# Expert phase: Vector-engine region merge moved one group ahead, with row indices split into a four-deep and a two-deep buffer

A Trainium2 kernel in raw Bass, reviewed for correctness before it was run.

## The reference

~~~python
import numpy as np
import jax
import jax.numpy as jnp
def _softmax(x, axis=-1):
    return jax.nn.softmax(x, axis=axis)
def _gelu(x):
    return jax.nn.gelu(x, approximate=True)
def _silu(x):
    return jax.nn.silu(x)
def _sigmoid(x):
    return jax.nn.sigmoid(x)
def _layernorm(x, axis=-1, eps=1e-05):
    m = jnp.mean(x, axis=axis, keepdims=True)
    v = jnp.var(x, axis=axis, keepdims=True)
    return (x - m) / jnp.sqrt(v + eps)
def _scatter_add(tgt, idx, src, axis=0):
    return tgt.at[idx].add(src)
def _segment_sum(src, seg, n):
    return jax.ops.segment_sum(src, seg, n)
kernel_name = 'mk_adaln_d1_jaxref_r8_ac5a52'
def setup_inputs(seed: int=0):
    np.random.seed(seed)
    _w = jnp.asarray
    def _L0_attn_setup():
        import jax, jax.numpy as jnp
        import numpy as np
        import math
        DIM = 128
        H = 16
        D = 64
        M = 64
        B = 1
        N = 256
        def _orf_omega(key):
            blocks = []
            n_blocks = (M + D - 1) // D
            for i in range(n_blocks):
                G = jax.random.normal(jax.random.fold_in(key, i), (D, D), dtype=jnp.float32)
                Q, _ = jnp.linalg.qr(G)
                blocks.append(Q.T)
            return jnp.concatenate(blocks, axis=0)[:M]
        def _phi(x, omega):
            proj = jnp.einsum('bhnd,md->bhnm', x, omega)
            norm = 0.5 * jnp.sum(x * x, axis=-1, keepdims=True)
            return jnp.exp(proj - norm) / math.sqrt(M)
        def _heads(t):
            b, n, _ = t.shape
            return t.reshape(b, n, H, D).transpose(0, 2, 1, 3)
        key = jax.random.key(seed)
        ks = jax.random.split(key, 7)
        inner = H * D
        x = jax.random.normal(ks[0], (B, N, DIM), dtype=jnp.float32)
        omega = _orf_omega(ks[1])
        wq = jax.random.normal(ks[2], (inner, DIM), dtype=jnp.float32) * 0.02
        wk = jax.random.normal(ks[3], (inner, DIM), dtype=jnp.float32) * 0.02
        wv = jax.random.normal(ks[4], (inner, DIM), dtype=jnp.float32) * 0.02
        wo = jax.random.normal(ks[5], (DIM, inner), dtype=jnp.float32) * 0.02
        bo = jnp.zeros((DIM,), dtype=jnp.float32)
        return {'x': x, 'omega': omega, 'wq': wq, 'wk': wk, 'wv': wv, 'wo': wo, 'bo': bo}
    _L0_attn_in = _L0_attn_setup()
    def _L0_ffn_setup():
        import math
        import jax, jax.numpy as jnp
        import numpy as np
        K = 2
        CAP_FACTOR = 1.0
        EPS = 1e-09
        key = jax.random.key(seed)
        ks = jax.random.split(key, 6)
        B, S, D, H, E = (4, 256, 128, 512, 8)
        x = jax.random.normal(ks[0], (B, S, D), jnp.float32)
        wg = jax.random.normal(ks[1], (D, E), jnp.float32) * 0.02
        w1 = jax.random.normal(ks[2], (E, D, H), jnp.float32) * 0.02
        b1 = jnp.zeros((E, H), jnp.float32)
        w2 = jax.random.normal(ks[3], (E, H, D), jnp.float32) * 0.02
        b2 = jnp.zeros((E, D), jnp.float32)
        return {'x': x, 'wg': wg, 'w1': w1, 'b1': b1, 'w2': w2, 'b2': b2}
    _L0_ffn_in = _L0_ffn_setup()
    _L0_c = _w((lambda *s: np.random.randn(*s).astype(np.float32) * 0.05)(4, 128))
    _L0_wmod = _w((lambda *s: np.random.randn(*s).astype(np.float32) * 0.05)(128, 6 * 128) * 128 ** (-0.5))
    _d = {'L0_attn_x': _L0_attn_in['x'], 'L0_attn_omega': _L0_attn_in['omega'], 'L0_attn_wq': _L0_attn_in['wq'], 'L0_attn_wk': _L0_attn_in['wk'], 'L0_attn_wv': _L0_attn_in['wv'], 'L0_attn_wo': _L0_attn_in['wo'], 'L0_attn_bo': _L0_attn_in['bo'], 'L0_ffn_wg': _L0_ffn_in['wg'], 'L0_ffn_w1': _L0_ffn_in['w1'], 'L0_ffn_b1': _L0_ffn_in['b1'], 'L0_ffn_w2': _L0_ffn_in['w2'], 'L0_ffn_b2': _L0_ffn_in['b2'], 'L0_c': _L0_c, 'L0_wmod': _L0_wmod}
    _x0 = _d['L0_attn_x']
    _d['L0_attn_x'] = jax.random.normal(jax.random.fold_in(jax.random.key(seed), 1), (4, 1024, 128), dtype=_x0.dtype)
    del _x0
    return _d
def reference(L0_attn_x, L0_attn_omega, L0_attn_wq, L0_attn_wk, L0_attn_wv, L0_attn_wo, L0_attn_bo, L0_ffn_wg, L0_ffn_w1, L0_ffn_b1, L0_ffn_w2, L0_ffn_b2, L0_c, L0_wmod):
    def _L0_attn_ref(x, omega, wq, wk, wv, wo, bo):
        import jax, jax.numpy as jnp
        import numpy as np
        import math
        DIM = 128
        H = 16
        D = 64
        M = 64
        B = 1
        N = 256
        def _orf_omega(key):
            blocks = []
            n_blocks = (M + D - 1) // D
            for i in range(n_blocks):
                G = jax.random.normal(jax.random.fold_in(key, i), (D, D), dtype=jnp.float32)
                Q, _ = jnp.linalg.qr(G)
                blocks.append(Q.T)
            return jnp.concatenate(blocks, axis=0)[:M]
        def _phi(x, omega):
            proj = jnp.einsum('bhnd,md->bhnm', x, omega)
            norm = 0.5 * jnp.sum(x * x, axis=-1, keepdims=True)
            return jnp.exp(proj - norm) / math.sqrt(M)
        def _heads(t):
            b, n, _ = t.shape
            return t.reshape(b, n, H, D).transpose(0, 2, 1, 3)
        b, n, _ = x.shape
        q = _heads(x @ wq.T)
        k = _heads(x @ wk.T)
        v = _heads(x @ wv.T)
        phi_q = _phi(q, omega)
        phi_k = _phi(k, omega)
        kv = jnp.einsum('bhnm,bhnd->bhnmd', phi_k, v)
        kv_cumsum = jnp.cumsum(kv, axis=2)
        k_cumsum = jnp.cumsum(phi_k, axis=2)
        out = jnp.einsum('bhnm,bhnmd->bhnd', phi_q, kv_cumsum)
        z = 1.0 / (jnp.einsum('bhnm,bhnm->bhn', phi_q, k_cumsum) + 1e-06)
        out = out * z[..., None]
        out = out.transpose(0, 2, 1, 3).reshape(b, n, H * D)
        return out @ wo.T + bo
    def _L0_ffn_ref(x, wg, w1, b1, w2, b2):
        import math
        import jax, jax.numpy as jnp
        import numpy as np
        K = 2
        CAP_FACTOR = 1.0
        EPS = 1e-09
        B, S, D = x.shape
        E = wg.shape[1]
        xt = x.reshape(-1, D)
        N = xt.shape[0]
        cap = int(math.ceil(CAP_FACTOR * K * N / E))
        logits = xt.astype(jnp.float32) @ wg.astype(jnp.float32)
        scores = jax.nn.softmax(logits, axis=-1)
        gvals, gidx = jax.lax.top_k(scores, K)
        gvals = gvals / jnp.clip(gvals.sum(-1, keepdims=True), EPS)
        offset = jnp.zeros((E,), jnp.int32)
        pos_l, keep_l = ([], [])
        for kk in range(K):
            m = jax.nn.one_hot(gidx[:, kk], E, dtype=jnp.int32)
            loc = jnp.cumsum(m, axis=0) - 1 + offset[None, :]
            offset = offset + m.sum(axis=0)
            pos = jnp.take_along_axis(loc, gidx[:, kk:kk + 1], axis=1)[:, 0]
            keep = pos < cap
            pos_l.append(jnp.where(keep, pos, 0))
            keep_l.append(keep)
        pos = jnp.stack(pos_l, axis=1)
        keep = jnp.stack(keep_l, axis=1)
        gvals = gvals * keep
        e_flat = gidx.reshape(-1)
        p_flat = pos.reshape(-1)
        kmask = keep.reshape(-1).astype(x.dtype)
        x_rep = jnp.repeat(xt, K, axis=0)
        disp = jnp.zeros((E, cap, D), x.dtype).at[e_flat, p_flat].add(x_rep * kmask[:, None])
        h = jax.nn.gelu(jnp.einsum('ecd,edh->ech', disp, w1) + b1[:, None, :], approximate=False)
        y = jnp.einsum('ech,ehd->ecd', h, w2) + b2[:, None, :]
        yk = y[e_flat, p_flat]
        w = gvals.reshape(-1).astype(x.dtype)
        out = (yk * w[:, None]).reshape(N, K, D).sum(axis=1)
        return out.reshape(B, S, D)
    x = L0_attn_x
    mod = (_silu(L0_c) @ L0_wmod).reshape(L0_c.shape[0], 6, 1, -1)
    sa, ca, ga, sb, cb, gb = (mod[:, 0], mod[:, 1], mod[:, 2], mod[:, 3], mod[:, 4], mod[:, 5])
    ga = (2 * (ga >= 0) - 1) * jnp.maximum(jnp.abs(ga), 0.25)
    gb = (2 * (gb >= 0) - 1) * jnp.maximum(jnp.abs(gb), 0.25)
    h = _layernorm(x, axis=-1) * (1 + ca) + sa
    x = x + ga * _L0_attn_ref(h, L0_attn_omega, L0_attn_wq, L0_attn_wk, L0_attn_wv, L0_attn_wo, L0_attn_bo)
    h = _layernorm(x, axis=-1) * (1 + cb) + sb
    x = x + gb * _L0_ffn_ref(h, L0_ffn_wg, L0_ffn_w1, L0_ffn_b1, L0_ffn_w2, L0_ffn_b2)
    return x
_drawn_inputs = setup_inputs
def setup_inputs(seed=0):
    import zlib
    import numpy as np
    out = dict(_drawn_inputs(seed))
    spreads = {'L0_attn_bo': (0.0, 0.32), 'L0_ffn_b1': (0.0, 0.8), 'L0_ffn_b2': (0.0, 0.465)}
    factors = {'L0_attn_omega': 8.0,
     'L0_attn_wq': 8.0,
     'L0_attn_wk': 8.0,
     'L0_attn_wv': 8.0,
     'L0_attn_wo': 8.0,
     'L0_ffn_wg': 3.209,
     'L0_ffn_w1': 6.043,
     'L0_ffn_w2': 5.489}
    for name, (base, spread) in spreads.items():
        noise = np.random.default_rng([zlib.crc32(name.encode()), seed]).standard_normal(out[name].shape)
        drawn = base * np.exp(spread * noise) if base else spread * noise
        out[name] = jnp.asarray(drawn.astype(out[name].dtype))
    for name, factor in factors.items():
        out[name] = (out[name] * factor).astype(out[name].dtype)
    return out
~~~

## The kernel before

This version passed the check below.

Parts that the change does not touch are left out, as marked.

~~~python
from contextlib import ExitStack
import concourse.bass as bass
from concourse import mybir
F32 = mybir.dt.float32
F32R = mybir.dt.float32r
BF16 = mybir.dt.bfloat16
I32 = mybir.dt.int32
U32 = mybir.dt.uint32
ALU = mybir.AluOpType
ACT = mybir.ActivationFunctionType
AX = mybir.AxisListType.X
P = 128
def build(nc, x, omega, wq, wk, wv, wo, bo, wg, w1, b1, w2, b2, cond, wmod, out):
    B, S, D = x.shape
    M, DH = omega.shape
    HD = wq.shape[0]
    H = HD // DH
    NP = H // 2
    E, _, HID = w1.shape
    KH = HID // P
    N = B * S
    NCH = N // P
    CPB = S // P
    SHIFT = CPB.bit_length() - 1
    CAP = (2 * N + E - 1) // E
    NSL = E * CAP // P
    TPE = CAP // P
    GS = 4
    NG = NSL // GS
    RW = D + 3
    BLANK = 8
    VW = DH + 1
    PW = 2 * VW
    SKIP = 200000
    FEATURE_SCALE = float(M) ** -0.5
    assert D == P and DH == 64 and M == 64 and E == 8 and CAP % (GS * P) == 0 and HD == 1024
    dispatched = nc.dram_tensor("dispatched", [2 * E * CAP, RW], F32, kind="Internal").ap()
    y_rows = nc.dram_tensor("y_rows", [2 * N, D], F32, kind="Internal").ap()
    with ExitStack() as ctx:
        def sb(name, shape, dt=F32):
            return ctx.enter_context(nc.sbuf_tensor(name, shape, dt))
        sems = {}
        def sem(name):
            if name not in sems:
                sems[name] = ctx.enter_context(nc.semaphore(name))
            return sems[name]
        def times(count, most=None):
            if not isinstance(count, int):
                return count
            return max(count, 0) if most is None else min(max(count, 0), most)
# ... lines 51 to 58 left out
        causal = sb("causal", [P, 4, P])
        keep = sb("keep", [P, NCH], U32)
        sa_col = sb("sa_col", [P, B + 1])
        ca_col = sb("ca_col", [P, B + 1])
# ... lines 63 to 83 left out
        psum = [ctx.enter_context(nc.psum_tensor(f"bank{i}", [P, 512], F32)) for i in range(8)]
# ... lines 85 to 103 left out
        def first_moments(dve, n):
            dve.wait_ge(sem("xn_ready"), n)
            moments(dve, "ln1", x_sb[:, bass.ds(n * D, D)], st1, mv1, var1, n + 1)
        def first_norm(dve, n, par):
            dve.wait_ge(sem("hT_in"), times(n - 1))
            dve.wait_ge(sem("ln1_rstd"), n + 1)
            dve.tensor_scalar(xn[par][:], x_sb[:, bass.ds(n * D, D)], mv1[:, 0:1], rs1[:, 0:1],
                              ALU.subtract, ALU.mult).then_inc(sem("xn_ready"), 1)
        def setup():
            with ExitStack() as tmp:
                def tsb(name, shape, dt=F32):
                    return tmp.enter_context(nc.sbuf_tensor(name, shape, dt))
# ... lines 116 to 126 left out
                with nc.Block() as block:
                    @block.sync
                    def _(sp):
# ... lines 130 to 148 left out
                        for i in range(2 * N // (P * BLANK)):
                            sp.dma_start(y_rows[i * P * BLANK:(i + 1) * P * BLANK, :].rearrange("(p r) d -> p (r d)", p=P),
                                         blank[0][:].rearrange("p r d -> p (r d)")[:, 0:BLANK * D]).then_inc(sem("y_zeroed"), 16)
                    @block.scalar
# ... lines 153 to 164 left out
                    def _(pool):
# ... lines 166 to 175 left out
                        pool.wait_ge(sem("p_chain"), 5)
                        nc.gpsimd.memset(blank[1][:, :, D:D + 1], float(SKIP)).then_inc(sem("blank_ready"), 1)
                        nc.gpsimd.tensor_copy(tri[:], causal[:, 0, :]).then_inc(sem("tables"), 1)
                        nc.gpsimd.memset(ones[:], 1.0).then_inc(sem("tables"), 1)
# ... lines 180 to 289 left out
        WEIGHTS = [(k, half) for k in ("q", "pq", "k", "v", "pk") for half in range(2)]
        setup()
        def attention():
            with ExitStack() as tmp:
                def tsb(name, shape, dt=F32):
                    return tmp.enter_context(nc.sbuf_tensor(name, shape, dt))
# ... lines 296 to 326 left out
                pair = tsb("pair", [P, 2])
                best = tsb("best", [P, E], U32)
                best_f = tsb("best_f", [P, 2])
                hot = tsb("hot", [P, 2 * E], BF16)
                place = tsb("place", [P, 2 * E])
                over = tsb("over", [P, 2 * E])
                slot_f = tsb("slot_f", [P, 2])
                slot = [tsb(f"slot{i}", [P, 2], I32) for i in range(2)]
                TURNS = {0: ["q0", "k0", "pq0", "pk0", "v0"], 1: ["q1", "k1", "pq1", "pk1", "v1"],
                         2: ["tk0", "tk1", "a0", "a2"], 3: ["tq0", "tq1", "a1", "a3"],
                         4: ["attT0", "o0", "o2"], 5: ["attT1", "o1", "o3"],
                         6: ["kv0", "kv1", "kv2"], 7: ["h2T", "lg", "rank", "wo", "hT"]}
                BANK = {k: b for b, ks in TURNS.items() for k in ks}
                BEFORE = {k: ks[i - 1] for ks in TURNS.values() for i, k in enumerate(ks)}
# ... lines 341 to 348 left out
                def live(c, ahead=0):
                    return not isinstance(c, int) or 0 <= c + ahead < NCH
                with nc.Block() as block:
                    @block.tensor
                    def _(pe):
                        def project(kind, c, par):
# ... lines 355 to 358 left out
                            o = psum[BANK[kind]][:]
                            w, half = kind[:-1], int(kind[-1])
                            cols = slice(half * 512, (half + 1) * 512)
                            pe.matmul(o, h_hi[par][:], wT_hi[w][:, cols], start=True, stop=False)
                            pe.matmul(o, h_hi[par][:], wT_lo[w][:, cols], start=False, stop=False)
                            pe.matmul(o, h_lo[par][:], wT_hi[w][:, cols], start=False, stop=True).then_inc(sem(kind + "_in"), 1)
                        def features_T(kind, c, par):
                            k, half = kind[1], int(kind[2])
                            if half:
                                pe.wait_ge(sem(f"t{k}0_out"), c + 1)
# ... lines 369 to 500 left out
                    def _(act):
                        def step(c, par):
# ... lines 503 to 551 left out
                            if live(c, 2):
# ... lines 553 to 555 left out
                                apart(act)
                                act.activation(h_full[:], psum[7][:, 0:P], ACT.Identity, bias=sa_col[:, bass.ds(b, 1)],
                                               scale=ca_col[:, bass.ds(b, 1)])
                                act.wait_ge(sem("v1_in"), times(c + 1))
                                apart(act)
                                act.activation(h_hi[par][:], psum[7][:, 0:P], ACT.Identity, bias=sa_col[:, bass.ds(b, 1)],
                                               scale=ca_col[:, bass.ds(b, 1)]).then_inc(sem("hT_out"), 1)
                        on_steps(act, step)
                    @block.vector
                    def _(dve):
                        def step(c, par):
# ... lines 567 to 646 left out
                            def find_slots():
# ... lines 648 to 651 left out
                                dve.wait_ge(sem("slot_step"), 5 * n - 3)
                                dve.scalar_tensor_tensor(out=place[:], in0=over[:], scalar=float(SKIP), in1=place[:],
                                                         op0=ALU.mult, op1=ALU.add).then_inc(sem("slot_step"), 1)
                                dve.wait_ge(sem("slot_step"), 5 * n - 2)
                                dve.tensor_tensor(place[:], place[:], hot[:], ALU.mult).then_inc(sem("slot_step"), 1)
                                dve.wait_ge(sem("slot_step"), 5 * n - 1)
                                dve.tensor_reduce(slot_f[:], place[:].rearrange("p (k e) -> p k e", e=E), AX, ALU.add).then_inc(sem("slot_step"), 1)
                                dve.wait_ge(sem("slot_step"), 5 * n)
                                dve.tensor_tensor(slot[par][:], slot_f[:], sign[:], ALU.mult).then_inc(sem("slot_ready"), 1)
                            if back and par == 0:
                                dve.wait_ge(sem("kv2_out"), c)
                                st = state[par][:].bitcast(U32)
                                dve.tensor_scalar(st, st, keep[:, bass.ds(c, 1)], None, ALU.bitwise_and)\
                                   .then_inc(sem("state_kept"), 2)
                            if isinstance(c, int) and c == 0:
                                dve.wait_ge(sem("later_loads"), 16 * 6)
                            if front:
                                sum_squares("q")
                            if live(c, -2):
                                choose()
                                find_weights()
                            if back:
                                mask(0)
                                mask(1)
                            if live(c, 3):
                                first_moments(dve, c + 3)
                            if front:
                                exponent("q")
                            if live(c, -2):
                                find_places()
                            if front:
                                sum_squares("k")
                            if live(c, -2):
                                find_slots()
                            if back:
                                mask(2)
                                mask(3)
                            if tail:
                                dve.wait_ge(sem("x2_ready"), times(c - 1))
                                dve.wait_ge(sem("wo_in"), c)
                                dve.tensor_tensor(upd[0][:], psum[7][:, 0:D], bo_b[:], ALU.add).then_inc(sem("wo_out"), 1)
                            if front:
                                exponent("k")
                            if back:
                                state_add(0)
                            if tail:
                                dve.wait_ge(sem("x2_ready"), c)
                                moments(dve, "ln2", x2_now[:], st2, mv2, var2, c)
                            if back:
                                normalise(0)
                                normalise(1)
                            if back:
                                state_add(1)
                                normalise(2)
                            if live(c, 2):
                                dve.wait_ge(sem("hT_out"), c + 3)
                                dve.tensor_tensor(h_lo[par][:], h_full[:], h_hi[par][:].bitcast(F32), ALU.subtract).then_inc(sem("h_split"), 1)
                            if live(c, 3):
                                first_norm(dve, c + 3, nxt)
                            if back:
                                normalise(3)
                                state_add(2)
                        on_steps(dve, step)
                    @block.gpsimd
                    def _(pool):
                        def bound_gates():
                            for m, t in enumerate((ga_b, gb_b)):
                                g = t[:, 0:B * D]
                                pool.tensor_scalar(sgn[:], g, 0.0, 2.0, ALU.is_ge, ALU.mult).then_inc(sem("gate_step"), 1)
                                pool.wait_ge(sem("gate_step"), 5 * m + 1)
                                pool.tensor_scalar(sgn[:], sgn[:], -1.0, None, ALU.add).then_inc(sem("gate_step"), 1)
                                pool.wait_ge(sem("gate_step"), 5 * m + 2)
                                pool.tensor_tensor(mag[:], g, sgn[:], ALU.mult).then_inc(sem("gate_step"), 1)
                                pool.wait_ge(sem("gate_step"), 5 * m + 3)
                                pool.tensor_scalar(mag[:], mag[:], 0.25, None, ALU.max).then_inc(sem("gate_step"), 1)
                                pool.wait_ge(sem("gate_step"), 5 * m + 4)
                                pool.tensor_tensor(g, sgn[:], mag[:], ALU.mult).then_inc(sem("gate_step"), 1)
                                pool.wait_ge(sem("gate_step"), 5 * m + 5)
                        def step(c, par):
                            nxt = 1 - par
                            if live(c, -2):
                                pool.wait_ge(sem("slot_ready"), c - 1)
                                apart(pool)
                                for k in range(2):
                                    pool.indirect_dma_start(
                                        out=dispatched[:, :], in_=h2_cur[par][:], in_offset=None,
                                        out_offset=bass.IndirectOffsetOnAxis(ap=slot[par][:, k:k + 1].bitcast(U32), axis=0),
                                        bounds_check=2 * E * CAP - 1, oob_is_err=False).then_inc(sem(f"sent{par}"), 16)
                            if live(c, 3):
                                rstd(pool, "ln1", var1, rs1, c + 4)
                            if live(c, -1):
                                n = c - 1
                                b = n >> SHIFT
                                xs = x_sb[:, bass.ds(n * D, D)]
                                pool.wait_ge(sem("wo_out"), c)
                                apart(pool)
                                pool.tensor_tensor(upd[1][:], upd[0][:], ga_b[:, bass.ds(b * D, D)], ALU.mult).then_inc(sem("norm2_step"), 1)
                                pool.wait_ge(sem("norm2_step"), 3 * c - 2)
                                apart(pool)
                                pool.tensor_tensor(x2_now[:], xs, upd[1][:], ALU.add).then_inc(sem("x2_ready"), 1)
                                pool.wait_ge(sem("x2_ready"), c)
                                apart(pool)
                                pool.tensor_copy(xs, x2_now[:])
                                rstd(pool, "ln2", var2, rs2, c)
                                pool.wait_ge(sem("ln2_rstd"), c)
                                apart(pool)
                                pool.tensor_scalar(xn2[:], x2_now[:], mv2[:, 0:1], rs2[:, 0:1], ALU.subtract, ALU.mult).then_inc(sem("norm2_step"), 1)
                                pool.wait_ge(sem("norm2_step"), 3 * c - 1)
                                apart(pool)
                                pool.tensor_tensor(xm2[:], xn2[:], cb_b[:, bass.ds(b * D, D)], ALU.mult).then_inc(sem("norm2_step"), 1)
                                pool.wait_ge(sem("norm2_step"), 3 * c)
                                pool.wait_ge(sem(f"sent{nxt}"), times(32 * (n >> 1)))
                                pool.wait_ge(sem("h2T_in"), times(c - 2))
                                apart(pool)
                                pool.tensor_copy(h2_cur[nxt][:, D:D + 1], token[:, bass.ds(n, 1)])
                                pool.tensor_tensor(h2_cur[nxt][:, 0:D], xm2[:], sb_b[:, bass.ds(b * D, D)], ALU.add).then_inc(sem("h2_ready"), 1)
                            if isinstance(c, int) and c == -2:
                                for i in range(2):
                                    pool.memset(v_sb[i][:, :, DH:VW], 1.0)
                                    pool.memset(state[i][:], 0.0).then_inc(sem("state_zeroed"), 1)
                                pool.wait_ge(sem("state_zeroed"), 2)
                            if isinstance(c, int) and c == -1:
                                bound_gates()
                            if isinstance(c, int) and c == 1:
                                pool.wait_ge(sem("dispatched_blank"), 16 * (2 * E * CAP // (P * BLANK)))
                        on_steps(pool, step)
                        for par in range(2):
                            pool.wait_ge(sem(f"sent{par}"), 16 * NCH)
                    @block.sync
                    def _(sp):
                        for e in range(2):
                            sp.dma_start(w1_nat[e][:], w1_rows[e * P:(e + 1) * P, :]).then_inc(sem(f"w1_in{e}"), 16)
                            sp.dma_start(w2_sb[e][:], w2_rows[:, e * KH:(e + 1) * KH, :]).then_inc(sem(f"w2_in{e}"), 16)
        KV_PAIRS = [(0, 1, 2), (3, 4, 5), (6, 7)]
        h2_cur = [sb(f"h2_cur{i}", [P, RW]) for i in range(2)]
        attention()
        def experts():
            with ExitStack() as tmp:
                def tsb(name, shape, dt=F32):
                    return tmp.enter_context(nc.sbuf_tensor(name, shape, dt))
                GW = GS * P
                region = [[tsb(f"region{k}_{i}", [P, GS, RW]) for i in range(2)] for k in range(2)]
                rows = [tsb(f"rows{i}", [P, GS, RW]) for i in range(2)]
                rowsT_hi = [tsb(f"rowsT_hi{i}", [P, GW], F32R) for i in range(2)]
                rowsT_lo = [tsb(f"rowsT_lo{i}", [P, GW], F32R) for i in range(2)]
                hidden = [tsb(f"hidden{i}", [P, KH, GW]) for i in range(2)]
                y_sb = [tsb(f"y_sb{i}", [P, GS, D]) for i in range(2)]
                row_id = [tsb(f"row_id{i}", [P, GS], I32) for i in range(4)]
                w1_hi = [tsb(f"w1_hi{i}", [P, HID], F32R) for i in range(2)]
                w1_lo = [tsb(f"w1_lo{i}", [P, HID], F32R) for i in range(2)]
                second = tsb("second", [P, NSL])
                slot_weight = [tsb(f"slot_weight{i}", [P, GS]) for i in range(4)]
                slot_rows = dispatched.rearrange("(a p) d -> p a d", p=P)
                GPE = TPE // GS
                BODY = 2 * GPE
                def on_groups(eng, step):
                    for j in range(BODY):
                        step(j, j, j // GPE)
                    with eng.Fori(1, NG // BODY - 1) as i:
                        for j in range(BODY):
                            step(i * BODY + j, j, i * 2 + j // GPE)
                    for j in range(BODY):
                        step(NG - BODY + j, j, E - 2 + j // GPE)
                def at_least(n, least):
                    return not isinstance(n, int) or n >= least
                def exists(e):
                    return not isinstance(e, int) or e < E
                with nc.Block() as block:
                    @block.sync
                    def _(sp):
                        def step(g, j, e):
                            par, w = j % 2, j // GPE
                            sp.wait_ge(sem("rows_ready"), times(g - 1))
                            for k in range(2):
                                sp.dma_start(region[k][par][:], slot_rows[:, bass.ds(g * GS + k * NSL, GS), :])\
                                  .then_inc(sem(f"region_in{par}"), 16)
                            if j % GPE == 0 and at_least(e, 1) and exists(e + 1):
                                sp.wait_ge(sem("w1_split"), e)
                                sp.dma_start(w1_nat[1 - w][:], w1_rows[bass.ds((e + 1) * P, P), :]).then_inc(sem(f"w1_in{1 - w}"), 16)
                        on_groups(sp, step)
                    @block.gpsimd
                    def _(pool):
                        def scatter(g, j, par):
                            pool.wait_ge(sem("y_out"), g + 1)
                            apart(pool)
                            for t in range(GS):
                                pool.indirect_dma_start(
                                    out=y_rows[:, :], out_offset=bass.IndirectOffsetOnAxis(ap=row_id[j][:, t:t + 1].bitcast(U32), axis=0),
                                    in_=y_sb[par][:, t, :], in_offset=None, bounds_check=2 * N - 1, oob_is_err=False,
                                ).then_inc(sem(f"y_stored{par}"), 16)
                        pool.wait_ge(sem("y_zeroed"), 16 * (2 * N // (P * BLANK)))
                        on_groups(pool, lambda g, j, e: scatter(g, j, j % 2))
                        for par in range(2):
                            pool.wait_ge(sem(f"y_stored{par}"), NG // 2 * 16 * GS)
                    @block.tensor
                    def _(pe):
                        def down(g, par, w):
                            pe.wait_ge(sem(f"w2_in{w}"), times(((g >> 2) + 1) * 16))
                            pe.wait_ge(sem("hid3_out"), g + 1)
                            pe.wait_ge(sem("y_out"), times(g - 1))
                            for t in range(GS):
                                for k in range(KH):
                                    mm = pe.matmul(psum[6 + par][:, t * D:(t + 1) * D], hidden[par][:, k, t * P:(t + 1) * P],
                                                   w2_sb[w][:, k, :], start=(k == 0), stop=(k == KH - 1))
                            mm.then_inc(sem("y_in"), 1)
                        def step(g, j, e):
                            par, w = j % 2, j // GPE
                            pe.wait_ge(sem("rows_ready"), g + 1)
                            pe.wait_ge(sem("rowsT_split"), times(g - 1))
                            for t in range(GS):
                                mm = pe.transpose(psum[par][:, t * P:(t + 1) * P], rows[par][:, t, 0:D], ident[:])
                            mm.then_inc(sem("rowsT_in"), 1)
                            if at_least(g, 2):
                                down(g - 2, par, 1 - w)
                            pe.wait_ge(sem("rowsT_split"), g + 1)
                            pe.wait_ge(sem("w1_split"), e + 1)
                            for k in range(KH):
                                pe.wait_ge(sem(f"hid{k}_out"), g)
                                o, ks = psum[2 + k][:], slice(k * P, (k + 1) * P)
                                pe.matmul(o, w1_hi[w][:, ks], rowsT_hi[par][:], start=True, stop=False)
                                pe.matmul(o, w1_lo[w][:, ks], rowsT_hi[par][:], start=False, stop=False)
                                pe.matmul(o, w1_hi[w][:, ks], rowsT_lo[par][:], start=False, stop=True).then_inc(sem(f"hid{k}_in"), 1)
                        on_groups(pe, step)
                        down(NG - 2, 0, 1)
                        down(NG - 1, 1, 1)
                    @block.scalar
                    def _(act):
                        def step(g, j, e):
                            par = j % 2
                            act.wait_ge(sem("rowsT_in"), g + 1)
                            act.wait_ge(sem("hid3_in"), times(g - 1))
                            act.copy(rowsT_hi[par][:], psum[par][:]).then_inc(sem("rowsT_hi_done"), 1)
                            act.wait_ge(sem("y_in"), times(g - 1))
                            for k in range(KH):
                                act.wait_ge(sem(f"hid{k}_in"), g + 1)
                                apart(act)
                                act.activation(hidden[par][:, k, :], psum[2 + k][:], ACT.Gelu,
                                               bias=b1_col[:, bass.ds(e * KH + k, 1)]).then_inc(sem(f"hid{k}_out"), 1)
                            if j % GPE == 1 and at_least(e, 1) and exists(e + 1):
                                w = j // GPE
                                act.wait_ge(sem("y_in"), g - 1)
                                act.dma_start(w2_sb[1 - w][:], w2_rows[:, bass.ds((e + 1) * KH, KH), :]).then_inc(sem(f"w2_in{1 - w}"), 16)
                        on_groups(act, step)
                    @block.vector
                    def _(dve):
                        def split_w1(e, w, g):
                            dve.wait_ge(sem(f"w1_in{w}"), ((e >> 1) + 1) * 16)
                            dve.wait_ge(sem("hid3_in"), times(g))
                            dve.tensor_copy(w1_hi[w][:], w1_nat[w][:]).then_inc(sem("w1_hi_done"), 1)
                            dve.wait_ge(sem("w1_hi_done"), e + 1)
                            dve.tensor_tensor(w1_lo[w][:], w1_nat[w][:], w1_hi[w][:].bitcast(F32), ALU.subtract).then_inc(sem("w1_split"), 1)
                        def merge(g, j, par):
                            dve.wait_ge(sem(f"region_in{par}"), ((g >> 1) + 1) * 32)
                            dve.wait_ge(sem("rowsT_in"), times(g - 1))
                            apart(dve)
                            of = second[:, bass.ds(g * GS, GS)]
                            dve.tensor_tensor(slot_weight[j][:], region[1][par][:, :, D + 2], of, ALU.mult).then_inc(sem("merge_step"), 1)
                            dve.wait_ge(sem("merge_step"), g + 2)
                            dve.tensor_tensor(slot_weight[j][:], slot_weight[j][:], region[0][par][:, :, D + 1], ALU.add)
                            apart(dve)
                            for t in range(GS):
                                ins = dve.scalar_tensor_tensor(out=rows[par][:, t, :], in0=region[1][par][:, t, :],
                                                               scalar=second[:, bass.ds(g * GS + t, 1)],
                                                               in1=region[0][par][:, t, :], op0=ALU.mult, op1=ALU.add)
                            ins.then_inc(sem("rows_ready"), 1)
                            dve.wait_ge(sem("rows_ready"), g + 1)
                            if at_least(g, 4):
                                dve.wait_ge(sem(f"y_stored{par}"), ((g - 2) >> 1) * 16 * GS)
                            apart(dve)
                            dve.scalar_tensor_tensor(out=row_id[j][:], in0=second[:, bass.ds(g * GS, GS)], scalar=float(N),
                                                     in1=rows[par][:, :, D], op0=ALU.mult, op1=ALU.add).then_inc(sem("ids_ready"), 1)
                        def y_out(g, j, par, e):
                            dve.wait_ge(sem("y_in"), g + 1)
                            dve.wait_ge(sem(f"y_stored{par}"), times((g >> 1) * 16 * GS))
                            dve.tensor_tensor(y_sb[par][:], psum[6 + par][:].rearrange("p (t d) -> p t d", d=D),
                                              b2_b[:, bass.ds(e * D, D)].unsqueeze(1).to_broadcast([P, GS, D]), ALU.add)\
                               .then_inc(sem("y_sum"), 1)
                            dve.wait_ge(sem("y_sum"), g + 1)
                            dve.tensor_tensor(y_sb[par][:], y_sb[par][:], slot_weight[j][:].unsqueeze(2).to_broadcast([P, GS, D]), ALU.mult)\
                               .then_inc(sem("y_out"), 1)
                        dve.tensor_tensor(second[:].rearrange("p (e t) -> p e t", t=TPE),
                                          slot_number[:].rearrange("p (e t) -> p e t", t=TPE),
                                          taken[:, 0:E].unsqueeze(2).to_broadcast([P, E, TPE]), ALU.is_gt).then_inc(sem("merge_step"), 1)
                        dve.wait_ge(sem("merge_step"), 1)
                        def step(g, j, e):
                            par, w = j % 2, j // GPE
                            merge(g, j, par)
                            dve.wait_ge(sem("rowsT_hi_done"), g + 1)
                            dve.tensor_tensor(rowsT_lo[par][:], psum[par][:], rowsT_hi[par][:].bitcast(F32), ALU.subtract).then_inc(sem("rowsT_split"), 1)
                            if j % GPE == 1 and exists(e + 1):
                                split_w1(e + 1, 1 - w, g - 1)
                            if at_least(g, 2):
                                y_out(g - 2, (j + 2) % 4, par, e - 1)
                        split_w1(0, 0, 0)
                        on_groups(dve, step)
                        y_out(NG - 2, 2, 0, E - 1)
                        y_out(NG - 1, 3, 1, E - 1)
        experts()
        def combine():
            with ExitStack() as tmp:
                def tsb(name, shape, dt=F32):
                    return tmp.enter_context(nc.sbuf_tensor(name, shape, dt))
                y = [[tsb(f"y{k}_{b}", [P, CPB, D]) for b in range(B)] for k in range(2)]
                y_v = y_rows.rearrange("(a p) d -> p a d", p=P)
                with nc.Block() as block:
                    @block.sync
                    def _(sp):
                        for b in range(B):
                            for k in range(2):
                                sp.dma_start(y[k][b][:], y_v[:, k * NCH + b * CPB:k * NCH + (b + 1) * CPB, :])\
                                  .then_inc(sem(f"y_loaded{b}"), 16)
                        for b in range(B):
                            if b < B - 1:
                                sp.wait_ge(sem("out_ready"), b + 1)
                            else:
                                sp.wait_ge(sem("combine_step"), 2 * B + 1)
                            sp.dma_start(out_v[:, b * CPB:(b + 1) * CPB, :],
                                         x_sb[:, b * CPB * D:(b + 1) * CPB * D].rearrange("p (c d) -> p c d", d=D)).then_inc(sem("out_stored"), 16)
                        sp.wait_ge(sem("out_stored"), 16 * B)
                    @block.vector
                    def _(dve):
                        for b in range(B):
                            y0, y1 = y[0][b][:], y[1][b][:]
                            dve.wait_ge(sem(f"y_loaded{b}"), 32)
                            dve.tensor_tensor(y0, y0, y1, ALU.add).then_inc(sem("combine_step"), 1)
                            dve.wait_ge(sem("combine_step"), 2 * b + 1)
                            dve.tensor_tensor(y0, y0, gb_b[:, b * D:(b + 1) * D].unsqueeze(1).to_broadcast([P, CPB, D]),
                                              ALU.mult).then_inc(sem("combine_step"), 1)
                        xs = x_sb[:, (B - 1) * CPB * D:B * CPB * D].rearrange("p (c d) -> p c d", d=D)
                        dve.wait_ge(sem("combine_step"), 2 * B)
                        dve.tensor_tensor(xs, xs, y[0][B - 1][:], ALU.add).then_inc(sem("combine_step"), 1)
                    @block.gpsimd
                    def _(pool):
                        for b in range(B - 1):
                            xs = x_sb[:, b * CPB * D:(b + 1) * CPB * D].rearrange("p (c d) -> p c d", d=D)
                            pool.wait_ge(sem("combine_step"), 2 * b + 2)
                            pool.tensor_tensor(xs, xs, y[0][b][:], ALU.add).then_inc(sem("out_ready"), 1)
        combine()
_INS = ["L0_attn_x", "L0_attn_omega", "L0_attn_wq", "L0_attn_wk", "L0_attn_wv", "L0_attn_wo", "L0_attn_bo",
        "L0_ffn_wg", "L0_ffn_w1", "L0_ffn_b1", "L0_ffn_w2", "L0_ffn_b2", "L0_c", "L0_wmod"]
_OUTS = [((4, 1024, 128), "float32")]
def kernel(**inputs):
    import numpy as _np
    import concourse.bacc as _bacc
    from concourse import mybir as _mybir
    from concourse.bass_utils import run_bass_kernel_spmd as _run
    nc = _bacc.Bacc("TRN2", target_bir_lowering=False, num_devices=1)
    arrays, args = {}, []
    for name in _INS:
        a = _np.ascontiguousarray(inputs[name])
        arrays[f"in_{name}_dram"] = a
        args.append(nc.dram_tensor(f"in_{name}_dram", a.shape, _mybir.dt.from_np(a.dtype), kind="ExternalInput").ap())
    for i, (shape, dtype) in enumerate(_OUTS):
        dt = _mybir.dt.from_np(_np.dtype(dtype))
        args.append(nc.dram_tensor(f"out_{i}_dram", shape, dt, kind="ExternalOutput").ap())
    build(nc, *args)
    r = _run(nc, [arrays], core_ids=[0])
    got = tuple(r.results[0][f"out_{i}_dram"] for i in range(len(_OUTS)))
    return got[0]
~~~

## The change

The change software-pipelines the Vector engine's part of the expert loop. The merge of group g+1 is issued in step g, after the low half of group g's transposed rows, so TensorE should find its next rows ready instead of waiting for them. Destination row numbers are first kept in `slot_id`, four deep. They are copied into the two-deep `row_id` just before the group's output is formed, so the merge no longer waits for earlier scatters.

~~~diff
--- before.py
+++ after.py
@@ -795,9 +795,10 @@
                 rowsT_hi = [tsb(f"rowsT_hi{i}", [P, GW], F32R) for i in range(2)]
                 rowsT_lo = [tsb(f"rowsT_lo{i}", [P, GW], F32R) for i in range(2)]
                 hidden = [tsb(f"hidden{i}", [P, KH, GW]) for i in range(2)]
                 y_sb = [tsb(f"y_sb{i}", [P, GS, D]) for i in range(2)]
-                row_id = [tsb(f"row_id{i}", [P, GS], I32) for i in range(4)]
+                slot_id = [tsb(f"slot_id{i}", [P, GS], I32) for i in range(4)]
+                row_id = [tsb(f"row_id{i}", [P, GS], I32) for i in range(2)]
                 w1_hi = [tsb(f"w1_hi{i}", [P, HID], F32R) for i in range(2)]
                 w1_lo = [tsb(f"w1_lo{i}", [P, HID], F32R) for i in range(2)]
                 second = tsb("second", [P, NSL])
                 slot_weight = [tsb(f"slot_weight{i}", [P, GS]) for i in range(4)]
@@ -830,18 +831,18 @@
                                 sp.dma_start(w1_nat[1 - w][:], w1_rows[bass.ds((e + 1) * P, P), :]).then_inc(sem(f"w1_in{1 - w}"), 16)
                         on_groups(sp, step)
                     @block.gpsimd
                     def _(pool):
-                        def scatter(g, j, par):
+                        def scatter(g, par):
                             pool.wait_ge(sem("y_out"), g + 1)
                             apart(pool)
                             for t in range(GS):
                                 pool.indirect_dma_start(
-                                    out=y_rows[:, :], out_offset=bass.IndirectOffsetOnAxis(ap=row_id[j][:, t:t + 1].bitcast(U32), axis=0),
+                                    out=y_rows[:, :], out_offset=bass.IndirectOffsetOnAxis(ap=row_id[par][:, t:t + 1].bitcast(U32), axis=0),
                                     in_=y_sb[par][:, t, :], in_offset=None, bounds_check=2 * N - 1, oob_is_err=False,
                                 ).then_inc(sem(f"y_stored{par}"), 16)
                         pool.wait_ge(sem("y_zeroed"), 16 * (2 * N // (P * BLANK)))
-                        on_groups(pool, lambda g, j, e: scatter(g, j, j % 2))
+                        on_groups(pool, lambda g, j, e: scatter(g, j % 2))
                         for par in range(2):
                             pool.wait_ge(sem(f"y_stored{par}"), NG // 2 * 16 * GS)
                     @block.tensor
                     def _(pe):
@@ -914,16 +915,15 @@
                                                                scalar=second[:, bass.ds(g * GS + t, 1)],
                                                                in1=region[0][par][:, t, :], op0=ALU.mult, op1=ALU.add)
                             ins.then_inc(sem("rows_ready"), 1)
                             dve.wait_ge(sem("rows_ready"), g + 1)
-                            if at_least(g, 4):
-                                dve.wait_ge(sem(f"y_stored{par}"), ((g - 2) >> 1) * 16 * GS)
                             apart(dve)
-                            dve.scalar_tensor_tensor(out=row_id[j][:], in0=second[:, bass.ds(g * GS, GS)], scalar=float(N),
+                            dve.scalar_tensor_tensor(out=slot_id[j][:], in0=second[:, bass.ds(g * GS, GS)], scalar=float(N),
                                                      in1=rows[par][:, :, D], op0=ALU.mult, op1=ALU.add).then_inc(sem("ids_ready"), 1)
                         def y_out(g, j, par, e):
                             dve.wait_ge(sem("y_in"), g + 1)
                             dve.wait_ge(sem(f"y_stored{par}"), times((g >> 1) * 16 * GS))
+                            dve.tensor_copy(row_id[par][:], slot_id[j][:])
                             dve.tensor_tensor(y_sb[par][:], psum[6 + par][:].rearrange("p (t d) -> p t d", d=D),
                                               b2_b[:, bass.ds(e * D, D)].unsqueeze(1).to_broadcast([P, GS, D]), ALU.add)\
                                .then_inc(sem("y_sum"), 1)
                             dve.wait_ge(sem("y_sum"), g + 1)
@@ -934,15 +934,17 @@
                                           taken[:, 0:E].unsqueeze(2).to_broadcast([P, E, TPE]), ALU.is_gt).then_inc(sem("merge_step"), 1)
                         dve.wait_ge(sem("merge_step"), 1)
                         def step(g, j, e):
                             par, w = j % 2, j // GPE
-                            merge(g, j, par)
                             dve.wait_ge(sem("rowsT_hi_done"), g + 1)
                             dve.tensor_tensor(rowsT_lo[par][:], psum[par][:], rowsT_hi[par][:].bitcast(F32), ALU.subtract).then_inc(sem("rowsT_split"), 1)
                             if j % GPE == 1 and exists(e + 1):
                                 split_w1(e + 1, 1 - w, g - 1)
+                            if not isinstance(g, int) or g + 1 < NG:
+                                merge(g + 1, (j + 1) % 4, 1 - par)
                             if at_least(g, 2):
                                 y_out(g - 2, (j + 2) % 4, par, e - 1)
+                        merge(0, 0, 0)
                         split_w1(0, 0, 0)
                         on_groups(dve, step)
                         y_out(NG - 2, 2, 0, E - 1)
                         y_out(NG - 1, 3, 1, E - 1)
~~~

## The check

The check is the build for the chip, then a run in the instruction-level simulator with its race detector on. The run must end, and the outputs must be finite and agree with the reference within bounds. The ways it can end:

A. it passes
B. a data race: two accesses to the same memory (SBUF, PSUM or DRAM) that nothing orders, a PSUM bank conflict among them
C. a semaphore race: a wait that different increments can meet, or an increment or clear that is not ordered with a wait and can change what the wait sees
D. deadlock or hang: instructions wait on each other for ever, whether the build finds the cycle, the simulator stops, or the run times out
E. NaN or inf turns up in an output or on the way
F. wrong values: finite, but they differ from the reference by more than the check allows
G. a read of memory that was never written or still holds another tile's data, or an access out of bounds
H. the build refuses the kernel: no space, an operand or instruction that the hardware rules do not allow, or a check of the builder such as low-precision accumulation
I. the chip stops the program with an error

## The review, before the run

Constants: N=4096, CAP=1024, NSL=64, TPE=8, NG=16, GPE=2, BODY=4. The Fori runs i=1,2.

**Trip coverage.** `merge(0, 0, 0)` runs ahead of the loop. The first static body merges 1–4, the Fori 5–12, and the last body 13–15, because `g + 1 < NG` drops 16. That makes sixteen merges. `merge_step` starts at 1 from `second`, so the wait `g + 2` stays exact. Indices agree: `(j + 1) % 4` is (g+1) mod 4, and `y_out` uses (g-2) mod 4.

**Deadlock.**
- `merge(g+1)` needs `region_in` from SP step g+1. SP there waits `rows_ready >= g`, which is merge(g-1), issued in DVE step g-2.
- Its `rowsT_in >= g` is already implied by `rowsT_hi_done >= g+1`.
- PE step g needs merge(g) from DVE step g-1. It runs `down(g-2)` before waiting for `rowsT_split >= g+1`, so `y_out(g-2)` in DVE step g can be served.
- `split_w1` waits for `hid3_in >= g-1`, which is PE step g-2, and for a w1 load whose `w1_split >= e` was met earlier.
- At the start, merge(0) waits only for the first region load. No cycle found.

**`region`.** SP refills for group g after `rows_ready >= g-1`. The last of the four row instructions posts that, after both weight operations. Safe.

**`rows`.** Merge(g+1) overwrites group g-1's rows after `rowsT_in >= g`. DVE's own index read was in step g-2, with later self-waits. Safe.

**`rowsT_lo` and PSUM.** Group g's write follows ACT's copy, which waited `hid3_in >= g-1`. Transposes into `psum[par]` still wait for `rowsT_split`, and `down` still waits for `y_out`. Issuing `rows_ready` earlier removes no order these rely on.

**`slot_id`.** Group g-2 is written in step g-3 and copied in step g. The Trainium skill's "VectorE: DVE Perf Modes" says a same-engine read after write needs a semaphore, so a wait or an explicit drain that covers the write must lie between.
- The merge of step g-2 supplies it with `merge_step`. For group 0, both `w1_hi_done` and later merges do.
- Reuse: the copy in step g-1 is followed by the `y_sum` wait before merge(g+1) overwrites it.

**`row_id`.** The copy follows `y_stored{par} >= (g >> 1) * 16 * GS`, so all four DMAs of scatter(g-2) are complete. Pool reads it after `y_out >= g+1`, posted by a later DVE instruction. Two buffers suffice, and dropping the merge's `y_stored` wait is justified.

**`slot_weight`, the place that deserves the least trust.** Four buffers now have no slack. Merge(g+1) in step g overwrites the buffer that the last multiply of `y_out(g-3)` read in step g-1. At g=4 that is `slot_weight[1]`: merge(5) against `y_out(1)`.
- On odd steps, `split_w1` contributes a `w1_hi_done` self-wait.
- On even steps, only `rowsT_hi_done`, `region_in` and `rowsT_in` lie between. None of them carries that multiply's completion, because `rows_ready` for group g was posted before it.
- The order therefore rests on DVE program order, with the `rowsT_lo` operation between. This is a write after a read in one FIFO engine. The multiply consumes its input before a later instruction writes, so values are right.
- A detector demanding a completion wait even for same-engine write-after-read would report it. The body of `apart` is not shown, so it cannot be counted as a fence.

**Semaphores.** `region_in`, `y_stored` and `w1_in` keep their producers and full-count waits, and no later group's increments can arrive before the wait they might satisfy.

**Dtypes and numerics.** Indices stay near 204,096 at most, below 2^24. The arithmetic is unchanged.

**Space, build and bounds.** Two extra [128, 4] int32 tensors add 32 bytes of data per partition. The largest Fori column is 12·4+3=51, below 64. Names do not collide in the shown code.

Chances: A 65, B 24, C 2, D 3, E 1, F 2, G 1, H 2, I 0.

Forecast: A.

## The result

The version failed with a data race.

~~~text
RaceCondition: Single-core race (core 0)
WRITE(slot_weight1) without proper synchronization with prior op READ(slot_weight1) which is DVE instruction #1951, but this WRITE is only synchronized with DVE instructions through #1950.
Prior Instruction I-5775 : DVE TensorTensor wait:S[y_sum]>=2 out=[dt.float32@y_sb1_set:[[512, 128], [1, 512]]] in=[dt.float32@y_sb1_set:[[512, 128], [1, 512]], dt.float32@slot_weight1_set:[[4, 128], [1, 4], [0, 128]]] op=AluOpType.mult  update:S[y_out]++1
Current Instruction I-5796 : DVE TensorTensor out=[dt.float32@slot_weight1_set:[[4, 128], [1, 4]]] in=[dt.float32@region1_1_set+130:[[524, 128], [131, 4]], dt.float32@second_set:R[DVE_tmp_5801][[64, 128], [1, 4]]] op=AluOpType.mult  update:S[merge_step]++1
~~~

## The repair

A later version passed the same check. Against the failing version:

~~~diff
--- before.py
+++ after.py
@@ -899,18 +899,19 @@
                             dve.wait_ge(sem(f"w1_in{w}"), ((e >> 1) + 1) * 16)
                             dve.wait_ge(sem("hid3_in"), times(g))
                             dve.tensor_copy(w1_hi[w][:], w1_nat[w][:]).then_inc(sem("w1_hi_done"), 1)
                             dve.wait_ge(sem("w1_hi_done"), e + 1)
                             dve.tensor_tensor(w1_lo[w][:], w1_nat[w][:], w1_hi[w][:].bitcast(F32), ALU.subtract).then_inc(sem("w1_split"), 1)
                         def merge(g, j, par):
                             dve.wait_ge(sem(f"region_in{par}"), ((g >> 1) + 1) * 32)
                             dve.wait_ge(sem("rowsT_in"), times(g - 1))
                             apart(dve)
+                            dve.wait_ge(sem("y_out"), times(g - 3))
                             of = second[:, bass.ds(g * GS, GS)]
                             dve.tensor_tensor(slot_weight[j][:], region[1][par][:, :, D + 2], of, ALU.mult).then_inc(sem("merge_step"), 1)
                             dve.wait_ge(sem("merge_step"), g + 2)
                             dve.tensor_tensor(slot_weight[j][:], slot_weight[j][:], region[0][par][:, :, D + 1], ALU.add)
                             apart(dve)
                             for t in range(GS):
                                 ins = dve.scalar_tensor_tensor(out=rows[par][:, t, :], in0=region[1][par][:, t, :],
                                                                scalar=second[:, bass.ds(g * GS + t, 1)],
                                                                in1=region[0][par][:, t, :], op0=ALU.mult, op1=ALU.add)
~~~

## Why

The fault is in the new order inside the DVE `step`. `merge(g + 1, (j + 1) % 4, 1 - par)` now runs one step earlier than before, while `slot_weight` still has four buffers. Group k's merge overwrites the buffer that group k-4's output multiply reads. That multiply is the second `tensor_tensor` of `y_out`, after the copy and the add, `dve.tensor_tensor(y_sb[par][:], y_sb[par][:], slot_weight[j][:]...`.

The printed instructions fix the trip. The prior read waits `S[y_sum]>=2`. Since `y_out` waits `g + 1`, it is y_out(1), issued in step 3. The current write goes to `slot_weight1` from `region1_1` with a register offset into `second`, so it is inside the Fori loop. Only j=0 there calls merge with buffer 1. With y_out(1) as the prior reader, this is the first trip (i=1), step 4, merge(5).

The DVE order between the two is:

1. Step 3, y_out(1): the copy to `row_id`, the add that posts `y_sum`, the wait for `y_sum` 2, then the multiply that posts `y_out`.
2. Step 4: the wait for `rowsT_hi_done` 5, then the `rowsT_lo` subtraction. j=0, so there is no `split_w1`.
3. merge(5): the wait for `region_in1` 96, the wait for `rowsT_in` 4, `apart(dve)`, then the write to `slot_weight[1]`.

None of these waits carries the multiply's completion.

- `rowsT_hi_done` 5 comes from ACT after TensorE's transposes of group 4. Those needed `rows_ready` 5, which merge(4) posted before y_out(1).
- The load behind `region_in1` 96 needed `rows_ready` 4, which merge(3) posted, and SP's earlier `w1_split` waits, which are older; none of them follows the multiply.
- `rowsT_in` 4 is older still.

The last DVE instruction that DVE itself waited for is the add that posts `y_sum`. That agrees with "only synchronized with DVE instructions through #1950", where the multiply is #1951. The `apart(dve)` call stands before the reported write, so it did not order this pair.

Before the change, merge(5) ran in step 5. The self-waits of merge(4) and y_out(2) in step 4 lay between it and the multiply. By count, each even step from 4 to 14 has the same gap, for groups 5, 7, 9, 11, 13 and 15. On the odd steps that merge, `split_w1` waits for `w1_hi_done`, which a later DVE instruction posts. The tool's message names the first pair; the other five are counted from the code, not reported.

The repair is one line in `merge`: `dve.wait_ge(sem("y_out"), times(g - 3))`. Group k's multiply posts the increment that brings `y_out` to k+1. Waiting for g-3 is therefore waiting for the multiply of group g-4, the last reader of the buffer. For g=5 it waits for 2, which is y_out(1).

The line adds no cycle. The holder, y_out(g-4) in step g-2, stands earlier in DVE's code than the waiter, merge(g) in step g-1. For groups 0 to 3 `times` gives a count of zero.

This is a real completion wait on the instruction named in the report, so it cures the missing order. The repair has no other lines. The split of `row_id` into `slot_id` and `row_id` is untouched and has nothing to do with the fault.

The evidence does not settle whether the write could ever have reached the buffer before the multiply had read it.

## On a chip

Probably only the checker objects: both instructions sit in the Vector engine's in-order queue, with the 512-column `rowsT_lo` subtraction between them, so the multiply should have read its weights first. That is an inference; the Trainium skill's "VectorE: DVE Perf Modes" reports stale data for same-engine read after write without a semaphore, and nothing shown measures write after read between two Vector instructions.

## The review in hindsight

The review named the exact pair, "merge(5) against `y_out(1)`" on `slot_weight[1]` at g=4. It saw that no wait carried the multiply's completion and gave B a 24, yet forecast A.

The sentence "The multiply consumes its input before a later instruction writes, so values are right." answers a question about values, and the run did not contradict it. The step that went wrong is the weighing after it. The check ran a race detector, the review named one "demanding a completion wait even for same-engine write-after-read", and the forecast took such a detector to be the less likely without support.

The review had used the stricter standard a few lines earlier. It accepted reuse of `slot_id` because the copy "is followed by the `y_sum` wait before merge(g+1) overwrites it", and reuse of `rows` because of "later self-waits". Among the same-engine pairs it lists, the even-step `slot_weight` pair is the one it leaves without such a wait.

The code also pointed that way. In the order before the change, the `merge_step` wait in merge(4) and the `y_sum` wait in y_out(2) stood between this read and this write. In `bound_gates`, the wait for `5 * m + 5` stands between the last read of `sgn` and its overwrite in the second pass, all on Pool.

## What to carry to other kernels

When an instruction group is moved one trip earlier in a ring of buffers, recompute for every buffer the last reader of the slot, and find a wait or an explicit drain that covers that reader. A wait met by the instruction just before the reader leaves the reader uncovered. Do this even where reader and writer share one in-order engine, because the race detector here refused a same-engine write after read. Check each parity of the loop, since a self-wait inside a conditional such as `split_w1` covers only the trips that run it.
